# A change to a kernel

A Trainium2 kernel in raw Bass. Each change is traced through the code before it is run; then its result is given, and at the end why.

## The inputs

From the reference program:

~~~python
kernel_name = 'mk_gnn_preln_d2_gnn_r8_d3d61d'
~~~

The reference program's inputs, by name, type and shape:

~~~text
x: float32 [1250, 1024]
src: int32 [20000]
dst: int32 [20000]
edge_weight: float32 [20000]
L0_gnn_wenc: float32 [500, 1024]
L0_gnn_benc: float32 [500]
L0_gnn_wdec: float32 [1024, 500]
L0_gnn_bdec: float32 [1024]
L0_gnn_conv_weight: float32 [500, 500]
L0_gnn_lin_weight: float32 [500, 500]
L1_gnn_W: float32 [1024, 1024]
L1_gnn_b: float32 [1024]
~~~

## The kernel

This version passes the check below. Parts that the changes do not touch are left out, as marked.

~~~python
from contextlib import ExitStack
import concourse.bass as bass
from concourse import mybir
ALU = mybir.AluOpType
ACT = mybir.ActivationFunctionType
AX = mybir.AxisListType.X
F32 = mybir.dt.float32
F32R = mybir.dt.float32r
F16 = mybir.dt.float16
BF16 = mybir.dt.bfloat16
I32 = mybir.dt.int32
U32 = mybir.dt.uint32
NODES, D, F, EDGES = 1250, 1024, 500, 20000
P = 128
T = 10
KD = D // P
KF = 4
FP = KF * P
B = 2 * P
NB = 5
S = 500
NS = 3
W = 25
NW = NODES // W
WS = S // W
WC = W * T
SUB = 5
SD = W // SUB
KC = SD * T
ROWS = NODES // SD
EP = 125
RG = ROWS // EP
ALIGN = 8
ROW = 128
HC = EDGES // ALIGN // EP
# ... lines 36 to 39 left out
XBANKS = 6
LATE = 2
XRING = 4
WPARTS = 3
LAG = 3
FIRST = 6
ZRING = 9
AHEAD = 2
HSCALE = 1024.0
MAGIC = 12582912.0
EPS = 1e-5
# ... lines 51 to 57 stand in the diff
    return min(P, F - P * f)
def block_cols(b):
    return min(B, NODES - B * b)
def agg_cols(n):
    return min(S, NODES - S * n)
def schedule():
    def turn(b):
        return [("t", b, q) for q in range(KD // 2)]
    def statistics(a, b):
        return [("stats", t) for t in range(a, b)] + [("roots", a, b)]
    def norms(b):
        return [("norm", 2 * b), ("norm", 2 * b + 1)]
    def encoder(b):
# ... lines 71 to 104 stand in the diff
    steps += [("lo", *g) for g in late]
    turned = [("c", t, q) for t in range(T) for q in range(len(QS))]
    steps += [("swl", 0), ("general",)]
    for n in range(NS):
        if n:
# ... lines 110 to 124 stand in the diff
    assert not turned
    for t in range(T):
# ... lines 127 to 131 left out
    for b in range(NB):
# ... lines 133 to 135 left out
        if b + 1 < NB:
            steps += [("z", b + 1, 0)]
# ... lines 138 to 144 stand in the diff
    banks_of, before_in_bank, accs, his, last, turns = {}, {}, {}, {}, {}, {}
    def bank_for(g, first, n):
        i = turns.get((first, n), 0)
        turns[first, n] = i + 1
        banks_of[g] = first + i % n
        before_in_bank[g] = last.get(banks_of[g])
        last[banks_of[g]] = g
    dense = (0, XBANKS)
    for s in STEPS:
        if s[0] == "p":
            dense = (0, 8)
        if s[0] == "swl":
            for f in range(KF):
# ... lines 158 to 169 stand in the diff
                if s[0] in ("t", "g", "s", "z"):
                    his[g] = len(his)
    cuts = {s: i for i, s in enumerate([s for s in STEPS if s[0] == "cut"])}
    with ExitStack() as ctx:
        base = (nc.sbuf_base + 31) // 32 * 32
        def at(name, shape, dt, off):
            n = 1
            for s in shape[1:]:
                n *= s
            assert base + off + n * (2 if dt in (F16, BF16) else 4) <= nc.sbuf_usable_end, name
            return nc.alloc_sbuf_tensor_at(name, shape, dt, offset=base + off)
        def sem(name):
            return ctx.enter_context(nc.semaphore(name))
# ... lines 183 to 192 left out
        wq = small("wq", [128, ROWS, WPARTS, 2], BF16)
# ... lines 194 to 202 left out
        ones = small("ones", [128, 2], F32)
        ones16 = small("ones16", [128, 1], F16)
        benc_c = small("benc_c", [P, KF], F32)
        stats = small("stats", [P, 2, 2, 6], F32)
# ... lines 207 to 210 left out
        deg = small("deg", [P, T], F32)
# ... lines 212 to 222 left out
        cap = small("cap", [EP, 1], F32)
        missed = small("missed", [1, 1], I32)
        dacc = small("dacc", [P, WC], F32)
        R_HT = (top[0] + 31) // 32 * 32
        R_C = R_HT + 40000
        R_H0T = R_HT + 65536 + 4 * B * ZRING
        R_STG = R_H0T + 32768
        R_RAW = R_STG + 4000 + 2048
        R_G = R_RAW + 20000
        R_OX = R_G + 40960
        R_X = R_OX + (RING * SUB * (256 + 8 * KC) + 31) // 32 * 32
        R_END = R_X + XRING * 4096
        assert R_C + 32768 <= R_H0T and base + R_END <= nc.sbuf_usable_end, (base + R_END, nc.sbuf_usable_end)
        hT = [at(f"hT{i}", [P, KF, NODES], F32R, R_HT + 20000 * i) for i in range(2)]
        cnt = at("cnt", [P, T, NODES], F16, R_C)
        h0T = [[at(f"h0T{b}{i}", [P, KD, B], F32R, R_H0T + 16384 * b + 8192 * i) for i in range(2)] for b in range(2)]
        stage = at("stage", [P, STG, WC], F32, R_STG)
        sig = at("sig", [P, 2, B], F32, R_STG + 4000)
        o_src = at("o_src", [128, RING, SUB, 128], BF16, R_OX)
# ... lines 242 to 254 stand in the diff
        units = [at(f"unit{i}", [P, UNITS, S], F32R, R_H0T + 16384 + 8000 * i) for i in range(2)]
        gen_i = [at(f"gen_i{i}", [EP, CH], I32, R_H0T + 16384 + 640 * i) for i in range(2)]
# ... lines 257 to 260 left out
        rest16 = [at(f"rest16_{i}", [P, WC], F16, R_STG + 2016 + 512 * i) for i in range(2)]
        raw = at("raw", [P, WS, T, W], F32, R_RAW)
        a2 = at("a2", [P, T, NODES], F16, R_OX)
        st = hT
        wd = [at("wd_hi", [P, KF, D], F32R, R_C + 16384), at("wd_lo", [P, KF, D], F32R, R_C)]
        x1_at = [4096 * i for i in range(4)] + [41984 + 4096 * i for i in range(4)] + [37888, 16384]
# ... lines 267 to 273 stand in the diff
        w1s = [at("w1_hi", [P, KD, D], F32R, R_HT), at("w1_lo", [P, KD, D], F32R, R_HT + 32768)]
        z = [at("z0", [P, ZRING, B], F32R, R_HT + 65536), at("z1", [P, ZRING, B], F32R, R_H0T + 20480)]
        cut_of = {
# ... lines 277 to 282 left out
        bank = [ctx.enter_context(nc.psum_tensor(f"bank{i}", [128, 512], F32)) for i in range(8)]
        wbank = bank[XBANKS:]
        heads_in = sem("heads_in")
# ... lines 286 to 292 stand in the diff
        w1_in = [sem(f"w1_in{i}") for i in range(W1_LOADS)]
        raw_in = [sem(f"raw_in{n}") for n in range(NS)]
        raw_again = sem("raw_again")
        xb_in = [sem(f"xb_in{t}") for t in range(T)]
        stage_out = [sem(f"stage_out{i}") for i in range(STG)]
        out_done = sem("out_done")
        iotas = sem("iotas")
# ... lines 300 to 304 left out
        fields_turned = sem("fields_turned")
        cols_ready = sem("cols_ready")
        cap_acc = sem("cap_acc")
        missed_ready = sem("missed_ready")
        key_ready = sem("key_ready")
        pair_ready = sem("pair_ready")
# ... lines 311 to 318 stand in the diff
        bank_free = sem("bank_free")
# ... lines 320 to 328 stand in the diff
        relu_ready = sem("relu_ready")
        wl_used = sem("wl_used")
# ... lines 331 to 337 stand in the diff
        bt_ready = sem("bt_ready")
        xo_ready = sem("xo_ready")
# ... lines 340 to 348 left out
        gen_deg = sem("gen_deg")
        block = ctx.enter_context(nc.Block())
        def acc_done(eng, g):
            eng.wait_ge(acc_ready, accs[g] + 1)
        def hi_done(eng, g):
            eng.wait_ge(hi_ready, his[g] + 1)
        def read_done(eng, g):
            eng.wait_ge(bank_free, accs[g] + 1)
        def cut_done(eng, name, k):
            eng.wait_ge(cut_ready[name], k + 1)
        roots = {(i, t): n + 1 for n, (i, t0, t1) in enumerate(
            [(int(s[0] == "roots1"), *s[1:]) for s in STEPS if s[0] in ("roots", "roots1")]) for t in range(t0, t1)}
        def cut_lo(eng, ops, s):
            raw_w, parts = cut_of[s[1]]
            eng.wait_ge(cut_hi, cuts[s] + 1)
            ops.tensor_tensor(parts[1][:, s[2], :], raw_w[:, s[2], :], parts[0][:, s[2], :].bitcast(F32),
                              ALU.subtract).then_inc(cut_ready[s[1]], 1)
# ... lines 366 to 372 left out
        def _(sp):
            def rows(a, t):
                return a[P * t:P * t + tile_rows(t), :]
            def load_raw(n, done):
                sp.dma_start(raw[:, 0:agg_cols(n) // W, :, :].rearrange("p w s d -> p w (s d)"),
                             adj[:, WS * n:WS * n + agg_cols(n) // W, :]).then_inc(done, 16)
            sp.dma_start(heads_i[:], heads_dst).then_inc(heads_in, 16)
# ... lines 380 to 388 stand in the diff
                    sp.wait_ge(stage_ready, w + 1)
                    sp.dma_start(adj[:, w, :], stage[:, w % STG, :]).then_inc(stage_out[w % STG], 16)
                elif s[0] == "general":
                    for i in range(STG):
                        sp.wait_ge(stage_out[i], 16 * len(range(i, NW, STG)))
                    sp.wait_ge(missed_ready, 1)
                    m = sp.value_load(missed[0:1, 0:1], min_val=0, max_val=1)
                    with sp.If(m != 0):
# ... lines 397 to 399 left out
                        sp.wait_ge(gen_out, 16 * 2 * NW)
# ... lines 401 to 409 stand in the diff
                        sp.dma_start(h0[0:tile_rows(t), t % XRING, :], rows(x, t)).then_inc(x_in[t], 16)
                elif s == ("load", "wc"):
                    acc_done(sp, ("t", NB - 1, KD // 2 - 1))
                    sp.dma_start(cut_of["wc"][0][:], wconv.rearrange("(k p) f -> p k f", p=P)).then_inc(cut_in["wc"], 16)
# ... lines 414 to 422 left out
                elif s[0] == "raw":
# ... lines 424 to 426 left out
                    else:
# ... lines 428 to 434 stand in the diff
                    sp.wait_ge(wl_used, NS)
                    for t in range(T):
                        if t == 4:
                            sp.wait_ge(unit_ready, T * NS)
# ... lines 439 to 442 left out
                elif s[0] == "layer1":
                    read_done(sp, ("p", T - 1, 1))
                    m = sp.value_load(missed[0:1, 0:1], min_val=0, max_val=1)
                    with sp.If(m != 0):
                        for b in range(NB):
                            if b:
                                sp.wait_ge(rest_used, b)
                            sp.dma_start(a2_rest[:, :, 0:block_cols(b)], rest[:, :, B * b:B * b + block_cols(b)]).then_inc(rest_in, 16)
                            sp.wait_ge(rest_in, 16 * (b + 1))
                        acc_done(sp, ("bias",))
                        for b in range(NB):
                            if b:
# ... lines 455 to 461 stand in the diff
                        half = slice(512 * i, 512 * (i + 1))
                        if i or t == T - 1:
                            read_done(sp, ("o", t, i))
                        if t == T - 1:
                            sp.dma_start(rows(out, t)[:, half], x1[t][0:tile_rows(t), half]).then_inc(out_done, 16)
# ... lines 467 to 470 left out
        def _(pool):
# ... lines 472 to 479 left out
            iota(iota_k[:], [[1, WC]], 1, 0)
# ... lines 481 to 528 stand in the diff
                    pool.wait_ge(bt_ready, t + 1)
                    pool.wait_ge(h1_ready, T)
                    nc.gpsimd.tensor_tensor(x1[t][0:n, :], x1[t][0:n, :], bt[0:n, :], ALU.add).then_inc(xo_ready, 1)
        @block.scalar
        def _(act):
            for s in STEPS:
                if s[0] == "norm":
# ... lines 536 to 538 left out
                    nc.scalar.activation(h0[0:n, t % XRING, :], h0[0:n, t % XRING, :], ACT.Relu, bias=nbias[0:n, t:t + 1],
# ... lines 540 to 546 stand in the diff
                        nc.scalar.activation(std[:, t0:t1 - 1], mv[:, t0:t1 - 1, 1], ACT.Sqrt, bias=epsc[:])
                        t0 = t1 - 1
                    nc.scalar.activation(std[0:n, t0:t1], mv[0:n, t0:t1, 1], ACT.Sqrt, bias=epsc[0:n, :]).then_inc(std_ready, 1)
                elif s[0] == "degrees":
                    act.wait_ge(deg_sums, 1)
# ... lines 552 to 558 left out
                elif s[0] == "t":
# ... lines 560 to 563 left out
                    acc_done(act, s)
                    nc.scalar.copy(h0T[b % 2][0][:, 2 * q:2 * q + 2, 0:n],
                                   bank[banks_of[s]][:, 0:2 * B].rearrange("p (k n) -> p k n", k=2)[:, :, 0:n]).then_inc(hi_ready, 1)
                elif s[0] == "e":
                    b, f = s[1:]
                    i, m, n = (b * KF + f) % 2, feat_rows(f), block_cols(b)
                    acc_done(act, s)
# ... lines 571 to 576 stand in the diff
                    t = s[1]
                    n = tile_rows(t)
                    acc_done(act, s)
# ... lines 580 to 587 stand in the diff
                    act.wait_ge(pair_used, w + 1)
                    o = wbank[w % 2][:, 0:2 * WC].rearrange("p (i c s d) -> p c i s d", i=SUB, c=2, s=T)
                    nc.scalar.copy(cnt[:, :, W * w:W * w + W].rearrange("p s (i d) -> p i s d", i=SUB), o[:, 0]).then_inc(cnt_ready, 1)
                    if w >= STG:
                        act.wait_ge(stage_out[w % STG], 16 * (w // STG))
                    nc.scalar.copy(stage[:, w % STG, :].rearrange("p (s i d) -> p i s d", s=T, i=SUB), o[:, 1]).then_inc(stage_ready, 1)
                elif s[0] == "general":
                    act.wait_ge(missed_ready, 1)
                    m = act.value_load(missed[0:1, 0:1], min_val=0, max_val=1)
# ... lines 597 to 603 stand in the diff
                            nc.scalar.copy(stage[:, 0, :], wbank[0][:, WC:2 * WC]).then_inc(gen_stage, 1)
                            nc.scalar.copy(cnt[:, :, bass.ds(w * W, W)],
                                           wbank[0][:, 0:WC].rearrange("p (s d) -> p s d", d=W)).then_inc(gen_stage, 1)
                            nc.scalar.copy(stage[:, 1, :], wbank[0][:, 0:WC]).then_inc(gen_stage, 1)
# ... lines 608 to 610 left out
                        with act.Fori(0, NW) as w:
                            act.wait_ge(gen_rest, 2 * w + 2)
                            act.dma_start(rest[:, :, bass.ds(w * W, W)], rest16[1][:].rearrange("p (t d) -> p t d", d=W)).then_inc(gen_out, 16)
# ... lines 614 to 620 stand in the diff
                    act.wait_ge(raw_in[n], 16)
# ... lines 622 to 645 left out
                elif s[0] == "z":
# ... lines 647 to 649 left out
                    nc.scalar.copy(z[0][:, (b * KD + k) % ZRING, 0:block_cols(b)], bank[banks_of[s]][:, 0:block_cols(b)]).then_inc(hi_ready, 1)
                elif s[0] == "o":
                    t = s[1]
# ... lines 653 to 659 stand in the diff
        @block.vector
        def _(dve):
            chain = [0]
            v = nc.vector
            def link(ins):
                chain[0] += 1
                ins.then_inc(vec, 1)
                dve.wait_ge(vec, chain[0])
# ... lines 668 to 670 left out
            def statistics(t, src, n, rows):
                for i in range(2):
                    if n > 1 and i == 0:
                        dve.wait_ge(mv_ready, n - 1)
                    ins = v.bn_stats(stats[0:rows, t % 2, i, :], src[:, 512 * i:512 * (i + 1)])
                link(ins)
                v.bn_aggr(mv[0:rows, t, :], stats[0:rows, t % 2, :, :].rearrange("p a b -> p (a b)")).then_inc(mv_ready, 1)
            def norm(t, scaled):
                n = tile_rows(t)
                dve.wait_ge(mv_ready, T * scaled + t + 1)
                dve.wait_ge(std_ready, roots[scaled, t])
                r, m = rstd[0:n, t:t + 1], nbias[0:n, t:t + 1]
                link(v.reciprocal(r, std[0:n, t:t + 1]))
# ... lines 684 to 690 stand in the diff
            dve.wait_ge(idents, 1)
            dve.wait_ge(heads_in, 16)
            link(v.tensor_copy(heads[:], heads_i[:]))
            for c in range(HC):
# ... lines 695 to 701 stand in the diff
                    t = s[1]
                    n = tile_rows(t)
                    dve.wait_ge(x_in[t], 16)
                    statistics(t, h0[0:n, t % XRING, :], t, n)
# ... lines 706 to 713 stand in the diff
                    sf, df, a, b, r = [e[:] for e in er]
                    f = [fld[:, i, :, :] for i in range(5)]
# ... lines 716 to 725 left out
                    link(v.tensor_scalar(a, df, 0.0, None, ALU.is_ge))
                    link(v.scalar_tensor_tensor(sf, df, float(SD), a, ALU.is_lt, ALU.mult))
# ... lines 728 to 739 stand in the diff
                    if w >= RING:
# ... lines 741 to 751 left out
                    for i in range(WPARTS):
                        ins = v.tensor_tensor(o_key[:, r, :, 1 + i, :].rearrange("p w (c i) -> p w c i", i=2), key,
                                              wq[:, ws, i, :].unsqueeze(2).broadcast_to([128, SUB, KC // 2, 2]), ALU.mult)
                    ins.then_inc(pair_ready, 1)
                elif s[:2] == ("lo", "t"):
# ... lines 757 to 760 left out
                    v.tensor_tensor(h0T[b % 2][1][:, 2 * q:2 * q + 2, 0:n],
                                    bank[banks_of[s]][:, 0:2 * B].rearrange("p (k n) -> p k n", k=2)[:, :, 0:n],
                                    h0T[b % 2][0][:, 2 * q:2 * q + 2, 0:n].bitcast(F32), ALU.subtract).then_inc(bank_free, 1)
# ... lines 764 to 770 stand in the diff
                    s = s[1:]
                    t = s[1]
# ... lines 773 to 859 left out
                elif s[0] == "s":
                    n = s[1]
                    c = agg_cols(n)
                    for f in range(KF):
                        g = ("s", n, f)
                        m = feat_rows(f)
# ... lines 866 to 874 stand in the diff
                    v.tensor_scalar(dis_u[:], dis[:], 1.0 / HSCALE, None, ALU.mult)
# ... lines 876 to 879 left out
                elif s[0] == "c":
# ... lines 881 to 884 left out
                    v.tensor_copy(a2[0:n, t, c0:c1], bank[banks_of[s]][0:n, 0:c1 - c0]).then_inc(bank_free, 1)
# ... lines 886 to 892 stand in the diff
                        acc_done(dve, g)
                        v.tensor_tensor(x1[t][0:n, half], bank[banks_of[g]][0:n, :], x1[t][0:n, half], ALU.add).then_inc(bank_free, 1)
# ... lines 895 to 930 left out
        def _(pe):
            def take(g):
                if before_in_bank[g] is not None:
                    read_done(pe, before_in_bank[g])
                elif banks_of[g] >= XBANKS:
                    pe.wait_ge(stage_ready, NW)
                return bank[banks_of[g]]
# ... lines 938 to 941 left out
            def layer1_z(o, b, f, tiles, parts):
                c = block_cols(b)
                for k in tiles:
# ... lines 945 to 947 left out
                    for part in parts:
# ... lines 949 to 951 left out
                        for i in range(2):
                            ins = pe.matmul(o, h1[i][0:n, k, 128 * f:128 * (f + 1)], moving,
                                            start=(k == 0 and part == 0 and i == 0),
                                            stop=(k == T - 1 and part == parts[-1] and i == 1),
                                            skip_group_check=True)
                return ins
            def layer1(parts):
                for s in STEPS[STEPS.index(("layer1",)) + 1:]:
                    if s[0] == "bias":
                        o = take(s)
                        pe.wait_ge(dis_ready, 1)
                        for k in range(T):
                            n = tile_rows(k)
                            for t in range(T):
                                ins = pe.matmul(o[0:tile_rows(t), 2 * t:2 * t + 2], a2[0:n, k, P * t:P * t + tile_rows(t)],
                                                dis16[0:n, k, :], start=(k == 0 and t == 0), stop=(k == T - 1 and len(parts) == 1),
                                                skip_group_check=True)
# ... lines 969 to 993 left out
                    elif s[0] == "o":
# ... lines 995 to 999 left out
                        for i, k in [(i, k) for k in range(KD) for i in range(2)] if t == 0 else [(i, k) for i in range(2) for k in range(KD)]:
# ... lines 1001 to 1004 left out
                            if k == KD - 1:
                                ins.then_inc(acc_ready, 1)
# ... lines 1007 to 1026 stand in the diff
                    if w >= 2:
                        pe.wait_ge(stage_ready, w - 1)
                    pe.wait_ge(pair_ready, w + 1)
                    for i in range(SUB):
                        o = wbank[w % 2][:, 2 * KC * i:2 * KC * (i + 1)]
                        pe.matmul(o, o_src[:, r, i, :], o_key[:, r, i, 0:2, :], start=(i == 0), stop=False, skip_group_check=True)
                        pe.matmul(o[:, KC:2 * KC], o_src[:, r, i, :], o_key[:, r, i, 2, :], start=False, stop=False,
                                  skip_group_check=True)
                        ins = pe.matmul(o[:, KC:2 * KC], o_src[:, r, i, :], o_key[:, r, i, 3, :], start=False, stop=(i == SUB - 1),
                                        skip_group_check=True)
# ... lines 1037 to 1123 left out
                elif s[0] == "c":
# ... lines 1125 to 1127 left out
                    first, end = QS[q]
                    for i in range(first, end):
                        w = tile_rows(i)
                        oi = o[0:n, P * (i - first):P * (i - first) + w]
                        ins = pe.matmul(oi, cnt[:, i, P * t:P * t + n], ident16[:, 0:w], start=(i == first), stop=(i != t),
                                        skip_group_check=True)
# ... lines 1134 to 1136 left out
                elif s[0] == "p":
                    t = s[1]
                    n = tile_rows(t)
                    for i in range(2):
                        g = ("p", t, i)
                        o = take(g)[0:n, :]
# ... lines 1143 to 1149 stand in the diff
                elif s[0] == "layer1":
                    few = pe.value_load(missed[0:1, 0:1], min_val=0, max_val=1)
# ... lines 1152 to 1156 left out
def kernel(**inputs):
# ... lines 1158 to 1161 left out
    def rows(v, pad):
        v = np.concatenate([v, np.full(ROW + ALIGN, pad, v.dtype)]).view(np.int32)
        return np.lib.stride_tricks.sliding_window_view(v, ROW)[0:EDGES + ALIGN:ALIGN]
# ... lines 1165 to 1171 stand in the diff
        "heads_dst": np.ascontiguousarray(a["dst"][::ALIGN].reshape(EP, HC)),
# ... lines 1173 to 1179 stand in the diff
    nc = bacc.Bacc("TRN2", target_bir_lowering=False, num_devices=1)
# ... lines 1181 to 1185 left out
~~~

## The check

Each version is built for the chip and then run in the instruction-level simulator with its race detector on. The run must end, and the outputs must be finite and agree with the reference within bounds. A version can fail by a data race, a semaphore race, a deadlock, NaN or inf, wrong values, a read of memory that it has not written, or a refusal by the build. The simulator fills memory that was never written with NaN and refuses most reads of bytes that still belong to an earlier tile.

## Change 1, to the kernel above

~~~diff
--- before.py
+++ after.py
@@ -51,7 +51,7 @@
 KEY, SLO, W1, W2, W3 = range(5)
 QS = ((0, 4), (4, 8), (8, 10))
 W1_LOADS = 4
-W1_CUTS = {(0, 3): (0,), (0, 4): (1, 2), (0, 5): (3,), (0, 6): (4, 5), (0, 7): (6, 7)}
+W1_CUTS = {(0, 0): (0, 1, 2, 3, 4), (0, 1): (5,), (0, 2): (6,), (0, 3): (7,)}
 def tile_rows(t):
     return min(P, NODES - P * t)
 def feat_rows(f):
@@ -71,34 +71,37 @@
         return [("e", b, f) for f in range(KF)]
     def mix(*lists):
         return [s for _, _, s in sorted(((j + 0.5) / len(l), i, s) for i, l in enumerate(lists) for j, s in enumerate(l))]
-    steps = statistics(0, 2) + norms(0) + turn(0) + [("edges",)] + statistics(2, 4) + [("hot", 0)] + norms(1) + [("hot", 1)]
-    steps += [("lo", *s) for s in turn(0)]
     cut_we = [("cut", "we", k) for k in range(KD)]
     cut_wc = [("cut", "wc", k) for k in range(KF)]
     cut_wl = [("cut", "wl", k) for k in range(KF)]
-    dense = cut_we[:4] + turn(1) + mix(cut_we[4:], statistics(4, 8)) + norms(2)
-    dense += encoder(0)[:2] + norms(3) + encoder(0)[2:] + turn(2) + mix(encoder(1), statistics(8, 10) + norms(4)) + turn(3)
-    dense += encoder(2) + turn(4) + [("load", "wc")] + encoder(3) + cut_wc + encoder(4) + [("load", "wl")]
+    steps = statistics(0, 2) + norms(0) + turn(0) + [("lo", *s) for s in turn(0)] + cut_we + statistics(2, 4)
+    dense = encoder(0)[:2] + norms(1) + [("edges",)] + turn(1) + encoder(0)[2:] + statistics(4, 6) + norms(2) + turn(2)
+    dense += mix(encoder(1), statistics(6, 8) + norms(3)) + turn(3) + mix(encoder(2), statistics(8, 10) + norms(4)) + turn(4)
+    dense += [("load", "wc")] + encoder(3) + cut_wc + encoder(4) + [("load", "wl")]
     dense += [("g", t) for t in range(5)] + mix(cut_wl, [("g", t) for t in range(5, T)])
-    cost = {"stats": 0.3, "roots": 0.0, "norm": 0.5, "cut": 0.3, "t": 0.8, "e": 2.5, "g": 3.0, "load": 0.0}
-    stream, late = [], []
+    cost = {"t": 0.8, "e": 2.5, "g": 2.6}
+    stream = [(0, ("hot", 0)), (0, ("hot", 1))]
     for w in range(NW):
         stream += [(w, ("win", w))]
         if w == WS + STG:
             stream += [(w, ("raw", 0))]
         if w + 2 < NW:
             stream += [(w, ("hot", w + 2))]
-    total, spent = sum(cost[s[0]] for s in dense), 0.0
-    for s in dense + [("end",)]:
-        while stream and (stream[0][0] * total <= spent * NW or s[0] == "end"):
-            steps += [stream.pop(0)[1]]
-            if steps[-1][0] == "hot" or len(late) > LAG:
+    begin = dense.index(("t", 1, KD // 2 - 1)) + 1
+    total, spent, late = sum(cost.get(s[0], 0.0) for s in dense[begin:]), 0.0, []
+    for i, s in enumerate(dense + [("end",)]):
+        while stream and i >= begin and (stream[0][0] * total <= spent * NW or s[0] == "end"):
+            if stream[0][1] == ("hot", 0):
                 steps += [("lo", *g) for g in late]
                 late = []
+            steps += [stream.pop(0)[1]]
+            if len(late) > LAG:
+                steps += [("lo", *late.pop(0))]
         if s[0] != "end":
             steps += [s]
-            spent += cost[s[0]]
-        if s[0] in ("e", "g") or s[0] == "t" and s[1]:
+            if i >= begin:
+                spent += cost.get(s[0], 0.0)
+        if s[0] in ("e", "g", "t", "edges"):
             late += [s]
         if len(late) > LAG:
             steps += [("lo", *late.pop(0))]
@@ -110,15 +113,19 @@
             steps += [("swl", n)]
         units = [("unit", n, k) for k in range(T)]
         steps += units[:AHEAD]
-        if n == 0:
-            steps += [("degrees",)]
         for k in range(T):
             steps += units[k + AHEAD:k + AHEAD + 1]
-            if n == 0 and k > 1 or n == 1:
+            if turned and (n == 0 and k > 1 or n == 1):
                 steps += [turned.pop(0) for _ in range(2) if turned]
+                if not turned:
+                    steps += [("load", "wd")]
             steps += [("sk", n, k)]
-            if n == NS - 1 and k < KF:
-                steps += [("cut", "wd", k)]
+            if n == 0:
+                steps += [("degree", k)]
+            if (n, k) == (1, 0):
+                steps += [("degrees",)]
+            if n == NS - 1 and k % 2 == 0 and k // 2 < KF:
+                steps += [("cut", "wd", k // 2)]
         if n + 1 < NS:
             steps += [("raw", n + 1)]
         steps += [("s", n)]
@@ -138,7 +145,7 @@
         steps += [("o", 2 * b + j) for j in range(2)]
     return steps
 def build(nc, x, edge_rows, heads_dst, nat_src, nat_dst, nat_w,
-          wenc, benc, wdec, bdec, wconv, wlin, w1, b1, out):
+          wenc, benc, wdec, wconv, wlin, w1, b1, out):
     adj = nc.dram_tensor("adj_scratch", (P, NW, WC), F32).ap()
     rest = nc.dram_tensor("rest_scratch", (P, T, NODES), F16).ap()
     STEPS = schedule()
@@ -158,12 +165,12 @@
                 bank_for(("s", s[1], f), *dense)
         elif s[0] == "c":
             bank_for(s, XBANKS, 8 - XBANKS)
-        elif s[0] in ("t", "e", "g", "z", "bias"):
+        elif s[0] in ("t", "e", "g", "z", "bias", "edges"):
             bank_for(s, *dense)
         elif s[0] in ("p", "o"):
             for i in range(2):
                 bank_for((*s, i), *dense)
-        if s[0] in ("t", "e", "g", "c", "z", "bias", "s", "p", "o"):
+        if s[0] in ("t", "e", "g", "c", "z", "bias", "s", "p", "o", "edges"):
             parts = {"s": KF, "p": 2, "o": 2}.get(s[0])
             for g in [s] if parts is None else [(*s, i) for i in range(parts)]:
                 accs[g] = len(accs)
@@ -242,13 +249,13 @@
         o_key = at("o_key", [128, RING, SUB, 1 + WPARTS, KC], BF16, R_OX + RING * SUB * 256)
         we = [at(f"we{i}", [P, KD, F], F32R, R_G + 16000 * i) for i in range(2)]
         h0 = at("h0", [P, XRING, D], F32, R_X)
-        edges = at("edges", [EP, RG, 3, ROW], I32, R_HT)
-        er = [at(f"er{i}", [EP, RG, ROW], F32, R_HT + 3072 + 1024 * i) for i in range(5)]
-        fld = at("fld", [EP, 5, RG, ROW], BF16, R_HT + 3072 + 1024 * 5)
-        heads_i = at("heads_i", [EP, HC], I32, R_HT + 10752)
-        heads = at("heads", [EP, HC], F32, R_HT + 10880)
-        firsts = at("firsts", [EP, ROWS], F16, R_HT + 11008)
-        before = at("before", [EP, HC, ROWS], F16, R_HT + 11520)
+        edges = at("edges", [EP, RG, 3, ROW], I32, R_RAW)
+        er = [at(f"er{i}", [EP, RG, ROW], F32, R_RAW + 3072 + 1024 * i) for i in range(5)]
+        fld = at("fld", [EP, 5, RG, ROW], BF16, R_RAW + 3072 + 1024 * 5)
+        heads_i = at("heads_i", [EP, HC], I32, R_RAW + 10752)
+        heads = at("heads", [EP, HC], F32, R_RAW + 10880)
+        firsts = at("firsts", [EP, ROWS], F16, R_RAW + 11008)
+        before = at("before", [EP, HC, ROWS], F16, R_C)
         wc = [at(f"wc{i}", [P, KF, F], F32R, R_X + 8000 * i) for i in range(2)]
         g_ = [at(f"g{i}", [P, T, F], F32R, R_G + 20000 * i) for i in range(2)]
         wl = [at(f"wl{i}", [P, KF, F], F32R, R_H0T + 8000 * i) for i in range(2)]
@@ -267,7 +274,6 @@
         x1 = [at(f"x1_{t}", [P, D], F32, R_H0T + o) for t, o in enumerate(x1_at)]
         relu1 = at("relu1", [P, 2, D], F32, R_H0T + 20480)
         b1_bc = at("b1_bc", [P, D], F32, R_H0T + 29696)
-        bd_bc = at("bd_bc", [P, D], F32, R_H0T + 33792)
         bt = at("bt", [P, D], F32, R_H0T + 33792)
         assert R_H0T + 58368 <= R_G
         h1 = [at("h1_hi", [P, T, D], F16, R_G), at("h1_lo", [P, T, D], F16, R_G + 20480)]
@@ -286,7 +292,6 @@
         before_ready = sem("before_ready")
         rows_in = sem("rows_in")
         benc_in = sem("benc_in")
-        bd_in = sem("bd_in")
         b1_in = sem("b1_in")
         x_in = [sem(f"x_in{t}") for t in range(T)]
         cut_in = {n: sem(f"{n}_in") for n in ("we", "wc", "wl", "wd")}
@@ -311,8 +316,7 @@
         pair_used = sem("pair_used")
         cnt_ready = sem("cnt_ready")
         stage_ready = sem("stage_ready")
-        deg_sum = sem("deg_sum")
-        deg_ready = sem("deg_ready")
+        bias_rows = sem("bias_rows")
         dis_ready = sem("dis_ready")
         acc_ready = sem("acc_ready")
         hi_ready = sem("hi_ready")
@@ -320,9 +324,9 @@
         cut_hi = sem("cut_hi")
         cut_ready = {n: sem(f"{n}_ready") for n in ("we", "wc", "wl", "wd", "w1")}
         sig_ready = sem("sig_ready")
-        hT_hi_ready = sem("hT_hi_ready")
         mv_ready = sem("mv_ready")
         std_ready = sem("std_ready")
+        deg_parts = sem("deg_parts")
         deg_sums = sem("deg_sums")
         dsq_ready = sem("dsq_ready")
         rstd_ready = sem("rstd_ready")
@@ -331,7 +335,6 @@
         unit_hi = sem("unit_hi")
         unit_ready = sem("unit_ready")
         unit_used = sem("unit_used")
-        xb_ready = sem("xb_ready")
         h1_hi_ready = sem("h1_hi_ready")
         h1_ready = sem("h1_ready")
         cb_ready = sem("cb_ready")
@@ -380,9 +383,8 @@
             for t in range(XRING):
                 sp.dma_start(h0[0:tile_rows(t), t, :], rows(x, t)).then_inc(x_in[t], 16)
                 if t == 1:
-                    sp.wait_ge(rows_in, 16 * RG)
-            sp.dma_start(cut_of["we"][0][:], wenc.rearrange("(k p) f -> p k f", p=P)).then_inc(cut_in["we"], 16)
-            sp.dma_start(benc_c[:], benc).then_inc(benc_in, 16)
+                    sp.dma_start(cut_of["we"][0][:], wenc.rearrange("(k p) f -> p k f", p=P)).then_inc(cut_in["we"], 16)
+                    sp.dma_start(benc_c[:], benc).then_inc(benc_in, 16)
             for s in STEPS:
                 if s[0] == "win":
                     w = s[1]
@@ -401,9 +403,7 @@
                         sp.wait_ge(gen_deg, NW + 1)
                         sp.wait_ge(raw_in[0], 16)
                         load_raw(0, raw_again)
-                    sp.wait_ge(deg_sum, NW)
-                    read_done(sp, ("e", NB - 1, KF - 1))
-                    sp.dma_start(bd_bc[:], bdec.broadcast_to([P, D])).then_inc(bd_in, 16)
+                    sp.wait_ge(stage_ready, NW)
                 elif s[0] == "t" and s[2] == KD // 2 - 1:
                     acc_done(sp, s)
                     for t in range(2 * s[1] + XRING, min(2 * s[1] + XRING + 2, T)):
@@ -428,7 +428,8 @@
                         for i in range(STG):
                             sp.wait_ge(stage_out[i], 16 * len(range(i, WS, STG)))
                     load_raw(n, raw_in[n])
-                elif s == ("s", NS - 2):
+                elif s == ("load", "wd"):
+                    sp.wait_ge(deg_sums, 1)
                     acc_done(sp, ("c", T - 1, len(QS) - 1))
                     sp.dma_start(cut_of["wd"][0][:], wdec.rearrange("(k p) f -> p k f", p=P)).then_inc(cut_in["wd"], 16)
                 elif s == ("s", NS - 1):
@@ -455,7 +456,7 @@
                                 acc_done(sp, ("z", b - 1, KD - 1))
                             sp.dma_start(a2_rest[:, :, 0:block_cols(b)], rest[:, :, B * b:B * b + block_cols(b)]).then_inc(rest_in, 16)
                             sp.wait_ge(rest_in, 16 * (NB + b + 1))
-                    sp.wait_ge(deg_sum, NW)
+                    sp.wait_ge(stage_ready, NW)
                 elif s[0] == "o":
                     t = s[1]
                     for i in range(2):
@@ -481,48 +482,27 @@
             nc.gpsimd.memset(epsc[:], EPS).then_inc(iotas, 1)
             nc.gpsimd.memset(ones[:], 1.0).then_inc(iotas, 1)
             nc.gpsimd.memset(ones16[:], 1.0).then_inc(iotas, 1)
-            nc.gpsimd.memset(dacc[:], 0.0).then_inc(iotas, 1)
             pool.wait_ge(starts_ready, 1)
             for j in range(RG):
                 nc.gpsimd.indirect_dma_start(edges[:, j, :, :].rearrange("p f e -> p (f e)"), None, edge_rows,
                                              bass.IndirectOffsetOnAxis(ap=start[:, j:j + 1], axis=0)).then_inc(rows_in, 16)
-            pool.wait_ge(iotas, 10)
+            pool.wait_ge(iotas, 9)
             for s in STEPS:
-                if s[0] == "cut" and s[1] in ("we", "wc", "wl"):
-                    cut_lo(pool, nc.gpsimd, s)
-                if s[0] == "e":
-                    b, f = s[1:]
-                    pool.wait_ge(sig_ready, b * KF + f + 1)
-                    if (b, f) == (0, 0):
-                        pool.wait_ge(cols_ready, 2)
-                    nc.gpsimd.tensor_copy(hT[0][0:feat_rows(f), f, B * b:B * b + block_cols(b)],
-                                          sig[0:feat_rows(f), (b * KF + f) % 2, 0:block_cols(b)]).then_inc(hT_hi_ready, 1)
-                if s[0] == "win":
-                    w = s[1]
-                    pool.wait_ge(cnt_ready, w + 1)
-                    if w:
-                        pool.wait_ge(deg_sum, w)
-                    nc.gpsimd.tensor_tensor(dacc[:].rearrange("p (s d) -> p s d", d=W), dacc[:].rearrange("p (s d) -> p s d", d=W),
-                                            cnt[:, :, W * w:W * w + W], ALU.add).then_inc(deg_sum, 1)
+                if s[0] == "edges":
+                    nc.gpsimd.memset(hT[0][96:128, KF - 1, :].bitcast(F32), 1.0).then_inc(bias_rows, 1)
+                    nc.gpsimd.memset(hT[1][96:128, KF - 1, :].bitcast(F32), 0.0).then_inc(bias_rows, 1)
                 elif s[0] == "general":
                     pool.wait_ge(missed_ready, 1)
                     m = pool.value_load(missed[0:1, 0:1], min_val=0, max_val=1)
                     with pool.If(m != 0):
-                        pool.wait_ge(deg_sum, NW)
+                        pool.wait_ge(stage_ready, NW)
                         nc.gpsimd.memset(dacc[:], 0.0).then_inc(gen_deg, 1)
                         with pool.Fori(0, NW) as w:
                             pool.wait_ge(gen_deg, w + 1)
                             pool.wait_ge(gen_stage, 3 * w + 3)
                             nc.gpsimd.tensor_tensor(dacc[:], dacc[:], stage[:, 1, :], ALU.add).then_inc(gen_deg, 1)
                         pool.wait_ge(gen_deg, NW + 1)
-                    pool.wait_ge(deg_sum, NW)
-                    nc.gpsimd.tensor_copy(ones[:, 1:2], ones[:, 0:1]).then_inc(deg_ready, 1)
-                elif s[0] == "p":
-                    t = s[1]
-                    n = tile_rows(t)
-                    pool.wait_ge(bd_in, 16)
-                    pool.wait_ge(xb_in[t], 16)
-                    nc.gpsimd.tensor_tensor(x1[t][0:n, :], x1[t][0:n, :], bd_bc[0:n, :], ALU.add).then_inc(xb_ready, 1)
+                    pool.wait_ge(stage_ready, NW)
                 elif s[0] == "o":
                     t = s[1]
                     n = tile_rows(t)
@@ -540,7 +520,7 @@
                                          scale=rstd[0:n, t:t + 1]).then_inc(relu_ready, 1)
                 elif s[0] in ("roots", "roots1"):
                     t0, t1 = s[1:]
-                    act.wait_ge(iotas, 10)
+                    act.wait_ge(iotas, 9)
                     act.wait_ge(mv_ready, T * (s[0] == "roots1") + t1)
                     n = tile_rows(t1 - 1)
                     if n < P and t1 - t0 > 1:
@@ -571,6 +551,10 @@
                     act.wait_ge(benc_in, 16)
                     if b * KF + f >= 2:
                         read_done(act, ("e", *divmod(b * KF + f - 2, KF)))
+                    if b == 0:
+                        act.wait_ge(bias_rows, 2)
+                    nc.scalar.activation(hT[0][0:m, f, B * b:B * b + n], bank[banks_of[s]][0:m, 0:n], ACT.Sigmoid,
+                                         bias=benc_c[0:m, f:f + 1])
                     nc.scalar.activation(sig[0:m, i, 0:n], bank[banks_of[s]][0:m, 0:n], ACT.Sigmoid,
                                          bias=benc_c[0:m, f:f + 1]).then_inc(sig_ready, 1)
                 elif s[0] == "g":
@@ -580,8 +564,8 @@
                     nc.scalar.copy(g_[0][0:n, t, :], bank[banks_of[s]][0:n, 0:F]).then_inc(hi_ready, 1)
                 elif s[0] == "edges":
                     act.wait_ge(fields_turned, 1)
-                    for i, o in enumerate((wbank[1][:, 0:ROWS], wbank[1][:, ROWS:2 * ROWS], bank[5][:, 0:ROWS])):
-                        ins = nc.scalar.copy(wq[:, :, i, :], o.unsqueeze(2).broadcast_to([128, ROWS, 2]))
+                    for i in range(2):
+                        ins = nc.scalar.copy(wq[:, :, i, :], wbank[1][:, ROWS * i:ROWS * (i + 1)].unsqueeze(2).broadcast_to([128, ROWS, 2]))
                     ins.then_inc(cols_ready, 1)
                 elif s[0] == "win":
                     w = s[1]
@@ -597,7 +581,7 @@
                     with act.If(m != 0):
                         for i in range(STG):
                             act.wait_ge(stage_out[i], 16 * len(range(i, NW, STG)))
-                        act.wait_ge(deg_sum, NW)
+                        act.wait_ge(stage_ready, NW)
                         with act.Fori(0, NW) as w:
                             act.wait_ge(gen_used, CH * w + CH + 1)
                             act.wait_ge(gen_deg, w + 1)
@@ -614,7 +598,7 @@
                             act.wait_ge(gen_out, 16 * NW + 16 * w + 16)
                         act.wait_ge(gen_rest, 2 * NW)
                         act.wait_ge(raw_again, 16)
-                    act.wait_ge(deg_sum, NW)
+                    act.wait_ge(stage_ready, NW)
                 elif s[0] == "unit":
                     n, k = s[1:]
                     u = n * T + k
@@ -653,7 +637,6 @@
                     n = tile_rows(t)
                     act.wait_ge(cb_ready, 1)
                     act.wait_ge(b1_in, 16)
-                    act.wait_ge(xb_ready, T)
                     if t >= 1:
                         act.wait_ge(xo_ready, t)
                     nc.scalar.activation(bt[0:n, :], b1_bc[0:n, :], ACT.Copy, scale=cb[0:n, t:t + 1]).then_inc(bt_ready, 1)
@@ -684,7 +667,7 @@
                 if scaled:
                     link(v.tensor_tensor(r, r, dis_s[0:n, t:t + 1], ALU.mult))
                 v.scalar_tensor_tensor(m, mv[0:n, t, 0:1], -1.0, r, ALU.mult, ALU.mult).then_inc(rstd_ready, 1)
-            dve.wait_ge(iotas, 10)
+            dve.wait_ge(iotas, 9)
             v.tensor_scalar(ident16[:], lane[:], pcol[:], None, ALU.is_equal)
             v.tensor_scalar(identb[:], lane[:], pcol[:], None, ALU.is_equal)
             v.tensor_scalar(ident[:], lane[:], pcol[:], None, ALU.is_equal).then_inc(idents, 1)
@@ -695,7 +678,7 @@
                 ins = v.tensor_scalar(before[:, c, :], firsts[:], heads[:, c:c + 1], None, ALU.is_gt)
             ins.then_inc(before_ready, 1)
             dve.wait_ge(starts_acc, 1)
-            link(v.tensor_scalar(start_f[:], bank[4][0:EP, 0:RG], -1.0, 0.0, ALU.add, ALU.max))
+            link(v.tensor_scalar(start_f[:], wbank[1][0:EP, 2 * ROWS + 2:2 * ROWS + 2 + RG], -1.0, 0.0, ALU.add, ALU.max))
             v.tensor_copy(start[:], start_f[:]).then_inc(starts_ready, 1)
             for s in STEPS:
                 if s[0] == "stats":
@@ -706,8 +689,7 @@
                 elif s[0] == "norm":
                     norm(s[1], 0)
                 elif s[0] == "cut":
-                    if s[1] in ("wd", "w1"):
-                        cut_lo(dve, v, s)
+                    cut_lo(dve, v, s)
                 elif s[0] == "edges":
                     dve.wait_ge(rows_in, 16 * RG)
                     wt = edges[:, :, 2, :].bitcast(F32)
@@ -728,12 +710,16 @@
                     v.tensor_reduce(cap[:], sf.rearrange("p g e -> p (g e)"), AX, ALU.add)
                     link(v.scalar_tensor_tensor(a, b, float(SD), df, ALU.mult, ALU.add))
                     v.scalar_tensor_tensor(f[KEY], a, 1.0, sf, ALU.add, ALU.mult).then_inc(fields_ready, 1)
+                elif s == ("lo", "edges"):
+                    s = s[1:]
+                    acc_done(dve, s)
+                    v.tensor_copy(wq[:, :, 2, :], bank[banks_of[s]][:, 0:ROWS].unsqueeze(2).broadcast_to([128, ROWS, 2])).then_inc(bank_free, 1)
                     dve.wait_ge(fields_turned, 1)
                     for i, o in enumerate((kkey, skey)):
                         ins = v.tensor_copy(o[:], wbank[0][:, ROWS * i:ROWS * (i + 1)].unsqueeze(2).broadcast_to([128, ROWS, 2]))
                     ins.then_inc(cols_ready, 1)
                     dve.wait_ge(cap_acc, 1)
-                    v.tensor_scalar(missed[:], bank[4][0:1, 0:1], float(EDGES), None, ALU.is_lt).then_inc(missed_ready, 1)
+                    v.tensor_scalar(missed[:], wbank[0][0:1, 2 * ROWS:2 * ROWS + 1], float(EDGES), None, ALU.is_lt).then_inc(missed_ready, 1)
                     dve.wait_ge(cols_ready, 2)
                 elif s[0] == "hot":
                     w = s[1]
@@ -764,7 +750,7 @@
                 elif s[:2] == ("lo", "e"):
                     b, f = s[2:]
                     m, n = feat_rows(f), block_cols(b)
-                    dve.wait_ge(hT_hi_ready, b * KF + f + 1)
+                    dve.wait_ge(sig_ready, b * KF + f + 1)
                     v.tensor_tensor(hT[1][0:m, f, B * b:B * b + n], sig[0:m, (b * KF + f) % 2, 0:n],
                                     hT[0][0:m, f, B * b:B * b + n].bitcast(F32), ALU.subtract).then_inc(bank_free, 1)
                 elif s[:2] == ("lo", "g"):
@@ -866,9 +852,17 @@
                         hi_done(dve, g)
                         v.tensor_tensor(st[1][0:m, f, S * n:S * n + c], bank[banks_of[g]][0:m, 0:c],
                                         st[0][0:m, f, S * n:S * n + c].bitcast(F32), ALU.subtract).then_inc(bank_free, 1)
+                elif s[0] == "degree":
+                    k = s[1]
+                    dve.wait_ge(cnt_ready, NW)
+                    v.tensor_reduce(deg[:, k:k + 1], cnt[:, k, :], AX, ALU.add).then_inc(deg_parts, 1)
                 elif s[0] == "degrees":
-                    dve.wait_ge(deg_ready, 1)
-                    link(v.tensor_reduce(deg[:], dacc[:].rearrange("p (s d) -> p s d", d=W), AX, ALU.add))
+                    m = dve.value_load(missed[0:1, 0:1], min_val=0, max_val=1)
+                    with dve.If(m != 0):
+                        dve.wait_ge(gen_deg, NW + 1)
+                        v.tensor_reduce(deg[:], dacc[:].rearrange("p (s d) -> p s d", d=W), AX, ALU.add).then_inc(gen_deg, 1)
+                        dve.wait_ge(gen_deg, NW + 2)
+                    dve.wait_ge(deg_parts, T)
                     v.tensor_scalar(deg[:], deg[:], 1.0, None, ALU.add).then_inc(deg_sums, 1)
                     dve.wait_ge(dsq_ready, 1)
                     link(v.reciprocal(dis[:], dsq[:]))
@@ -886,7 +880,7 @@
                 elif s[0] == "p":
                     t = s[1]
                     n = tile_rows(t)
-                    dve.wait_ge(xb_ready, t + 1)
+                    dve.wait_ge(xb_in[t], 16)
                     for i in range(2):
                         g = ("p", t, i)
                         half = slice(512 * i, 512 * (i + 1))
@@ -1007,20 +1001,21 @@
             pe.wait_ge(before_ready, 1)
             for j in range(RG):
                 for c in range(HC):
-                    ins = pe.matmul(bank[4][0:EP, j:j + 1], before[:, c, EP * j:EP * (j + 1)], ones16[0:EP, :],
+                    ins = pe.matmul(wbank[1][0:EP, 2 * ROWS + 2 + j:2 * ROWS + 3 + j], before[:, c, EP * j:EP * (j + 1)], ones16[0:EP, :],
                                     start=(j == 0 and c == 0), stop=(c == HC - 1), skip_group_check=True)
             ins.then_inc(starts_acc, 1)
             for s in STEPS:
                 if s[0] == "edges":
                     pe.wait_ge(fields_ready, 1)
-                    for i, (o, c) in enumerate(((wbank[0], 0), (wbank[0], ROWS), (wbank[1], 0), (wbank[1], ROWS), (bank[5], 0))):
+                    for i, (o, c) in enumerate(((wbank[0], 0), (wbank[0], ROWS), (wbank[1], 0), (wbank[1], ROWS), (take(s), 0))):
                         for j in range(RG):
                             ins = pe.matmul(o[:, c + EP * j:c + EP * (j + 1)], fld[:, i, j, :], identb[0:EP, 0:EP],
                                             start=(c == 0 and j == 0), stop=True, skip_group_check=True)
-                    ins.then_inc(fields_turned, 1)
-                    pe.matmul(bank[4][0:1, 0:1], cap[:], ones[0:EP, 0:1], start=True, stop=True).then_inc(cap_acc, 1)
-                    pe.wait_ge(missed_ready, 1)
-                    pe.wait_ge(cols_ready, 2)
+                        if i == 3:
+                            ins.then_inc(fields_turned, 1)
+                    ins.then_inc(acc_ready, 1)
+                    pe.matmul(wbank[0][0:1, 2 * ROWS:2 * ROWS + 1], cap[:], ones[0:EP, 0:1], start=False, stop=True,
+                              skip_group_check=True).then_inc(cap_acc, 1)
                 elif s[0] == "win":
                     w = s[1]
                     r = w % RING
@@ -1143,7 +1138,7 @@
                         read_done(pe, ("s", (P * t + n - 1) // S, KF - 1))
                         for k in range(KF):
                             cut_done(pe, "wd", k)
-                            r = feat_rows(k)
+                            r = feat_rows(k) + (k == KF - 1)
                             ins = product(o, [st[j][0:r, k, P * t:P * t + n] for j in range(2)],
                                           [wd[j][0:r, k, 512 * i:512 * (i + 1)] for j in range(2)], k == 0, k == KF - 1)
                         ins.then_inc(acc_ready, 1)
@@ -1165,7 +1160,7 @@
     def natural(v):
         return np.ascontiguousarray(v.reshape(EP, CH))
     def padded(v):
-        return np.ascontiguousarray(np.concatenate([v, np.zeros((FP - F, *v.shape[1:]), v.dtype)]))
+        return np.ascontiguousarray(np.concatenate([v, np.zeros((FP - len(v), *v.shape[1:]), v.dtype)]))
     arrays = {
         "x": a["x"],
         "edge_rows": np.concatenate([rows(a["src"], 0), rows(a["dst"], -1), rows(a["edge_weight"], 0)], axis=1),
@@ -1173,7 +1168,7 @@
         "nat_src": natural(a["src"]), "nat_dst": natural(a["dst"]), "nat_w": natural(a["edge_weight"]),
         "wenc": np.ascontiguousarray(a["L0_gnn_wenc"].T),
         "benc": np.ascontiguousarray(padded(a["L0_gnn_benc"]).reshape(KF, P).T),
-        "wdec": padded(a["L0_gnn_wdec"].T), "bdec": a["L0_gnn_bdec"].reshape(1, D),
+        "wdec": padded(np.concatenate([a["L0_gnn_wdec"].T, a["L0_gnn_bdec"].reshape(1, D)])),
         "wconv": padded(a["L0_gnn_conv_weight"]), "wlin": padded(a["L0_gnn_lin_weight"].T),
         "w1": np.ascontiguousarray(a["L1_gnn_W"].T), "b1": a["L1_gnn_b"].reshape(1, D),
     }
~~~

### Trace

1. Hunks in order.
 - `W1_CUTS`: earlier w1 cuts.
 - `schedule()`: edges later, `late` handling changed, `degree`, `("load","wd")` and wd cuts moved.
 - `bdec` argument removed; "edges" becomes a banked group in `accs`.
 - `edges`, `er`, `fld`, `heads*`, `firsts` move to R_RAW; `before` moves to R_C.
 - `bd_bc`, `bd_in`, `deg_sum`, `deg_ready`, `hT_hi_ready`, `xb_ready` removed; `bias_rows`, `deg_parts` added.
 - SP: load order and waits. Pool: cuts, copies, degree sums and bias adds removed; two memsets of hT rows added; `iotas` 10 to 9.
 - Act: sigmoid written twice; `wq` copies reduced to two parts.
 - DVE: all cuts, `("lo","edges")`, `degree`, and `missed` read from `wbank[0]`.
 - PE: starts in `wbank[1]`, fifth field in `take(s)`, cap in `wbank[0]`, two waits removed, one more wdec row.
 - Host: bdec appended to wdec.

2. SBUF moves. RG = 250/125 = 2 and HC = 20. Edges take 2·3·128·4 = 3072 bytes, er five times 1024 up to 8192, fld 2560 up to 10752, heads_i 80, heads 80, firsts 500 up to 11508. All lie inside raw's 20000. `before` is 20·250·2 = 10000 bytes at R_C, where cnt starts; cnt is written only by windows, which come after `starts_acc` through the starts, edges and pair chain. `load_raw(0)` waits for stored windows, which follow `acc_done(dve, ("edges",))`, so the fld reads are finished. hT at R_HT is now free for the early memset. Closed.

3. Schedule by hand, LAG = 3. Turn(0) takes banks 0 to 3 and its lo steps follow. `e00` and `e01` take banks 4 and 5; edges takes bank 0, whose earlier group t(0,0) has been read. Late: e00, e01, edges, t(1,0) makes four, so lo e00 is popped; then t(1,1) pops lo e01, t(1,2) pops lo edges, t(1,3) pops lo t(1,0). At `begin`, `("hot", 0)` flushes t(1,1) to t(1,3). t(1,3) takes bank 4 and needs lo e00, which stands earlier. `bank_free` is counted in accs order, and the FIFO keeps that order. Act's edges step comes before turn(1), so lo edges can meet `cols_ready` 2. No cycle here.

4. Does x arrive in time? t(0,3) loads tiles 4 and 5, t(1,3) loads 6 and 7, t(2,3) loads 8 and 9; statistics (4,6), (6,8), (8,10) each stand later. Window stores on SP wait for an act step that stands at the same or an earlier place. The last window is flushed by "end". Closed.

5. Bias row. Row 500 of wdec is k = 3, partition 116; `r = feat_rows(k) + 1` is 117. `padded` now adds 512 − 501 = 11 rows. Pool writes 1.0 and 0.0 on partitions 96 to 127; act waits `bias_rows` 2 for every e of b = 0 before its sigmoid covers rows 0 to 115. DVE's low part follows `sig_ready`, which follows that wait. The later "s" low part names only `feat_rows`, so row 116 of hT[1] survives; the "s" high write is left out. Removing `bd_bc` is consistent, and `wait_ge(xb_in[t], 16)` now covers x1 directly.

6. Sigmoid. The hT write precedes the sig write on act, and only sig increments. ScalarE is strict FIFO by the Trainium skill's PSUM page, and the code already covers several writes with one increment on the last. PE's g steps wait on lines left out.

7. Degrees. Old dacc[p,s,d] summed over windows and then over d equals the sum of `cnt[:, k, :]` over NODES. `cnt_ready` NW is waited; `deg_parts` reaches 10 before `deg` is increased by 1. Degrees stands at (1,0), after ten degree steps. `turned` has 30 entries: 16 go in n = 0 (k = 2 to 9), 14 in n = 1 by k = 6, where `("load","wd")` follows; `deg_sums` guards cnt before wd overwrites. The raw wd place and some dis readers are left out. DVE reads `missed` long after its own write, with `link` waits between; PE's read follows `pair_ready` increments issued after that write. Nine memset/iota increments match the one removed.

8. Starts in `wbank[1]`: columns 502 and 503 of 512. Act and DVE meet that bank in order: DVE reads it before `starts_ready`, and the field transposes come after `fields_ready`. Closed. The fifth field goes to `take(s)` and only DVE reads it after `acc_done`. Act reads only `wbank[1]` after `fields_turned`, set at i = 3, while PE then writes only bank 0 and bank 6.

9. Cap in `wbank[0]`, bank 6, column 500. Bits: i = 0 started the bank and columns 0 to 499 were written, so column 500 is clear and `start=False` overwrites. The value is right. What holds this write apart from DVE's reads of the same bank? PE issues `ins.then_inc(acc_ready, 1)` on the last transpose, then the cap matmul with `cap_acc`. DVE does `acc_done(dve, s)`, copies bank 0 into wq, waits `fields_turned`, then reads `wbank[0][:, ROWS * i:ROWS * (i + 1)]` for kkey and skey. `dve.wait_ge(cap_acc, 1)` stands only after both copies. Both semaphores waited before the copies were raised before the cap matmul; PE waits for nothing from DVE in between. So a PE write to partition 0 of bank 6 and a DVE read of partitions 0 to 127 of bank 6 have no order. The columns are disjoint (500 against 0 to 499), but the skill's PSUM page says that collision is by bank and quadrant and that disjoint columns collide too. Before the change cap lay in `bank[4]`, which nobody else read then.

10. Does time hide it? DVE first moves 500 elements of wq, probably longer than a one-column matmul, so the two may not meet in a given run. That is no ordering. A check by order at bank level reports it; a check by bytes or by coincidence in time would not.

11. W1 cuts. Cuts 0 to 4 now come at key (0,0); the w1 loads, their waits and the z loop are left out, so neither a cycle nor an overlap can be shown. The memset through `.bitcast(F32)` writes 1.0 and 0.0 into an F32R tensor; the Trainium skill does not say that this is refused.

12. Weighing: layout, bank counts, bias row and degree sums close. The one fault on the printed lines is bank 6 in the edges step, the cap write against DVE's kkey/skey reads, unordered on every schedule though perhaps not coincident. The forecast is a race report on that bank, with real doubt over how the detector measures it.

Verdict before the run: it fails with a data race (chance of passing: 42 in 100).

### Result

The version failed with a data race.

~~~text
PsumBankConflict: PSUM bank conflict (core 0): DVE READ(bank6) and the earlier PE WRITE(bank6) both use PSUM bank 6, partitions 0-31, and nothing orders them: the earlier instruction is PE instruction #115 and engine DVE is only synchronized with PE instructions through #114.
Prior Instruction I-2923 :  PE Matmult out=[dt.float32@bank6_set+500:[[512, 1], [1, 1]]] in=[dt.float32@ones_60_set:[[2, 125], [1, 1]], dt.float32@cap_80_set:[[1, 125], [1, 1]]] start_tensor_calc=False stop_tensor_calc=True tile_size=(128, 32) tile_position=(0, 0)  update:S[cap_acc]++1
Current Instruction I-1514 : DVE TensorCopy wait:S[fields_turned]>=1 out=[dt.bfloat16@kkey_49_set:[[500, 128], [1, 500]]] in=[dt.float32@bank6_set:[[512, 128], [1, 250], [0, 2]]] 
~~~

## Trying a fix

Step 9 found this. The prior PE Matmult I-2923 is the cap write at `bank6_set+500`, PE #115; the DVE TensorCopy to `kkey` waits only for `fields_turned`, reaching #114. The existing `cap_acc` wait must precede both `kkey` and `skey` reads.

~~~diff
--- before.py
+++ after.py
@@ -715,9 +715,8 @@
                     acc_done(dve, s)
                     v.tensor_copy(wq[:, :, 2, :], bank[banks_of[s]][:, 0:ROWS].unsqueeze(2).broadcast_to([128, ROWS, 2])).then_inc(bank_free, 1)
-                    dve.wait_ge(fields_turned, 1)
+                    dve.wait_ge(cap_acc, 1)
                     for i, o in enumerate((kkey, skey)):
                         ins = v.tensor_copy(o[:], wbank[0][:, ROWS * i:ROWS * (i + 1)].unsqueeze(2).broadcast_to([128, ROWS, 2]))
                     ins.then_inc(cols_ready, 1)
-                    dve.wait_ge(cap_acc, 1)
                     v.tensor_scalar(missed[:], wbank[0][0:1, 2 * ROWS:2 * ROWS + 1], float(EDGES), None, ALU.is_lt).then_inc(missed_ready, 1)
                     dve.wait_ge(cols_ready, 2)
~~~

The cap matmul is PE's last instruction of the edges step, so `cap_acc` covers the transposes as well and replaces the `fields_turned` wait. PE awaits nothing from this DVE step before raising it, so no cycle forms. The next write to bank 6 follows `pair_ready`, after the `missed` read. Later faults may still show: the moved w1 cuts, the wd load and the first readers of `dis` rest partly on left-out lines. Chance of passing: 66 in 100.

The patched version deadlocked.

~~~text
DeadlockException: Deadlock detected!
simulate(): machine quiescent with 25 timeline(s) still parked — deadlock:
  core 0 I-1846: parked on SemWait { wait: SyncWait { sync_type: semaphore, id: 162, ant_name: Some("cut_hi"), wait_mode: sem_ge_imm, wait_value: Some(9), wait_reg: None }, receive_overhead_ns: 7 }
  core 0 I-1848: parked on DeviceAcquire { device: Engine { engine: DVE, component: WAIT_STAGE }, role: OTHER, parts: DeviceParts { mask: 65535, mode: 0 } }
  core 0 I-1850: parked on DeviceAcquire { device: Engine { engine: DVE, component: WAIT_STAGE }, role: OTHER, parts: DeviceParts { mask: 65535, mode: 0 } }
  core 0 I-1852: parked on DeviceAcquire { device: Engine { engine: DVE, component: WAIT_STAGE }, role: OTHER, parts: DeviceParts { mask: 65535, mode: 0 } }
[cut]
~~~

### A second try, on top of the first

The bank 6 conflict is gone; a deadlock it hid now shows. DVE instruction I-1846 waits for `cut_hi` 9. The eight `we` cuts count first, so 9 is `("cut", "wc", 0)`. With `LAG` 3, the lo steps of e(3,1), e(3,2) and e(3,3) are still pending there. ScalarE's e(3,3) waits `read_done` of e(3,1), raised by DVE's lo step, which now stands behind that cut. ScalarE's part of the cut, likely the source of `cut_hi`, stands behind e(3,3). Calling `cut_lo` for all cuts on DVE set this off; Pool had taken the `wc` cuts. Emitting the pending lo steps before the `wc` cuts breaks the cycle and keeps DVE's new work. The `wl` cuts follow only pending g steps, on which ScalarE does not wait. The rest is cut.

~~~diff
--- before.py
+++ after.py
@@ -98,4 +98,7 @@
             if len(late) > LAG:
                 steps += [("lo", *late.pop(0))]
+        if s[:2] == ("cut", "wc"):
+            steps += [("lo", *g) for g in late]
+            late = []
         if s[0] != "end":
             steps += [s]
~~~

Lo e(3,1) frees ScalarE's e(3,3), whose `sig_ready` frees lo e(3,3); the cut then follows on both engines. The flush keeps the order in which `bank_free` is counted. Later e steps return to the usual lag: e(4,2) waits lo e(4,0), which stands after e(4,3) with only `hot` steps between. What remains open is the later, so far unrun part: degrees, the wd load and the w1 cuts, partly on left-out lines. Chance of passing: 66 in 100.

The patched version passed the check.

The run confirms that the two patches together suffice in the simulator; the patched version was not run on a chip. Both cure by order: `cap_acc` covers bank 6, and the flush breaks the cycle, though only lo e(3,1) had to precede the cut. What is given up is the freedom to place the kkey and skey copies before the cap matmul and three lo steps after the cut. The source of `cut_hi` was a guess at left-out lines; the flush moves only lo steps and lifts that wait, so its ninth increment needed a lo step that stood behind the cut. The first try's "waits only for `fields_turned`, reaching #114" is inexact: `fields_turned` is raised after the fourth field, and #114, directly before the cap matmul, is the last transpose of the fifth, which DVE had waited for through `acc_done`.

## Why change 1 failed

The deciding rule for the first fault, from the skill's PSUM page, is conflict by bank and 32-partition quadrant; disjoint columns do not help. Before the change cap went to `bank[4]`, away from kkey's and skey's source. A chip is exposed too: the page measures a TensorE write overlapping a VectorE read as `PSUM_COLLISION` with wrong data. Whether the two overlap in a given execution was not measured.

The second fault's rule is that an engine working in order must not stand at a wait whose fulfilment needs a later step of its own. ScalarE's two-slot `sig` makes an e step need DVE's lo step of the e step two before, while `LAG` holds that lo step back. Before the change the waiting half of the `wc` cut stood in Pool's stream, so DVE could go on to that lo step.

The trace in hindsight. Step 9 named the exact pair of the first fault, and the trace's verdict of a data race came true. Step 12's "The one fault on the printed lines" is false: the deadlock also follows from printed lines, apart from the source of `cut_hi`. Step 1 noted that DVE takes all cuts, but step 3 followed the schedule only as far as `("hot", 0)` and did not reach the `wc` cuts. Step 2's "written only by windows" leaves out the general step, which also copies into `cnt`; that step comes later still, so the conclusion stands. The result settles the doubt of steps 10 and 12: the checker reports by order at bank level. The remark there that the wq copy is "probably longer" than the matmul was a guess and remains unsettled. Steps 5, 6, 7 and 11 leaned on lines left out, as they said; the pass of the patched version shows no fault there under this check.

To carry over. When a matmul's output moves into spare columns of a PSUM bank that another engine reads, check that each of that engine's accesses to the same bank and 32-partition quadrant is ordered before or after that matmul; a wait on a semaphore raised by an earlier matmul does not order it. When a waiting step moves to another engine, check that nothing the wait needs, directly or through other engines, stands later in that engine's own order.
